# A change to a kernel

A Trainium2 kernel in Tile. Each change is traced through the code before it is run; then its result is given, and at the end why.

## The inputs

The reference program's inputs, by name, type and shape:

~~~text
x: float32 [4, 32, 32, 384]
L0_conv_w_q: float32 [384, 384]
L0_conv_b_q: float32 [384]
L0_conv_w_off0: float32 [3, 3, 64, 384]
L0_conv_b_off0: float32 [384]
L0_conv_ln_g: float32 [384]
L0_conv_ln_b: float32 [384]
L0_conv_w_offp: float32 [64, 2]
L0_conv_w_k: float32 [384, 384]
L0_conv_b_k: float32 [384]
L0_conv_w_v: float32 [384, 384]
L0_conv_b_v: float32 [384]
L0_conv_w_out: float32 [384, 384]
L0_conv_b_out: float32 [384]
L0_conv_rpe: float32 [63, 63, 6]
L1_conv_Wqkv: float32 [384, 1152]
L1_conv_Wg: float32 [384, 384]
L1_conv_bg: float32 [384]
L1_conv_Wconv: float32 [3, 3, 1, 384]
L1_conv_bconv: float32 [384]
L1_conv_Wproj: float32 [384, 384]
L1_conv_sim_alpha: float32 [1]
L1_conv_sim_beta: float32 [1]
L1_conv_group_gamma: float32 [1]
L3_conv_Wv: float32 [384, 384]
L3_conv_bv: float32 [384]
L3_conv_Wa: float32 [384, 81]
L3_conv_ba: float32 [81]
~~~

## The kernel

This version passes the check below. Parts that the changes do not touch are left out, as marked.

~~~python
from contextlib import ExitStack, contextmanager
import numpy as np
import concourse.bass as bass
import concourse.tile as tile
from concourse import mybir
from concourse.masks import make_identity
F32 = mybir.dt.float32
I32 = mybir.dt.int32
AF = mybir.ActivationFunctionType
ALU = mybir.AluOpType
AX = mybir.AxisListType
PSUM = bass.MemoryType.PSUM
DRAM = bass.MemoryType.DRAM
P = 128
NB, HW, C = 4, 32, 384
N = HW * HW
KC = C // P
NJ = N // P
G, GC = 6, 64
NH1, HD1 = 12, 32
M1 = N // 4
PW = HW + 2
NWIN = HW
WIN = HW // 2 + 2
TAB = NWIN + WIN - 1
UP = 2 * TAB - 1
WROW = HW + 4
NSTRIP = HW // 2
STRIP = UP * WROW
SLOTS = N + HW + 2
ROWP = 385
C_BQ, C_BOFF, C_BK, C_BOUT, C_BG, C_BCONV, C_WCONV = range(7)
NCOL = 6 + 9
R_LNG, R_LNB, R_BV0, R_BV3 = 0, C, 2 * C, 3 * C
R_BA = 4 * C
R_WOFFP = R_BA + 81
R_SCAL = R_WOFFP + 2 * GC
NROW = R_SCAL + 3
TRUNK_STEPS, FRONT_STEPS, LEAD = 1109.0, 714.0, 0.1
def bc(ap, axis, n):
    u = ap.unsqueeze(axis)
    shape = list(u.shape)
    shape[axis] = n
    return u.broadcast_to(shape)
class Net:
    def __init__(self, ctx, tc, a):
        self.tc, self.nc, self.a = tc, tc.nc, a
        nc = self.nc
        pool = lambda name, bufs, **kw: ctx.enter_context(
            tc.tile_pool(name=name, bufs=bufs, **kw)
# ... lines 51 to 60 left out
    def nm(self, base):
        self.n += 1
        return f"{base}_{self.n}"
    def ct(self, shape, name, dt=F32):
        return self.const.tile(shape, dt, tag=name, name=name)
    def big(self):
        return self.ps2.tile([P, N], F32, tag="big", name=self.nm("big"))
    def bank(self):
        return self.ps1.tile([P, 512], F32, tag="bank", name=self.nm("bank"))
    def consts(self):
        nc, a = self.nc, self.a
        self.ident = self.ct([P, P], "ident")
        make_identity(nc, self.ident)
        self.ones = self.ct([P, P], "ones")
        nc.gpsimd.memset(self.ones, 1.0)
        self.eps = self.ct([P, 2], "eps")
        for i, v in enumerate((1e-5, 1e-3)):
            nc.gpsimd.memset(self.eps[:, i : i + 1], v)
        self.cols = self.ct([P, KC, NCOL], "cols")
        nc.sync.dma_start(self.cols, a["cols"].rearrange("(k p) v -> p k v", p=P))
        self.boff = self.ct([P, KC, 2], "boff")
        src = a["cols"].rearrange("(k g c) v -> g c k v", g=2, c=GC)
        for g in range(2):
            for h in range(2):
                nc.scalar.dma_start(
                    self.boff[GC * h : GC * (h + 1), :, g], src[g, :, :, C_BOFF]
                )
        self.rows = self.ct([P, NROW], "rows")
# ... lines 89 to 103 left out
        nc.scalar.dma_start(self.wnorm, a["wnorm"].partition_broadcast(P))
        nc.vector.tensor_scalar(self.wnorm, self.wnorm, 0.2, None, ALU.mult)
        self.ref = self.ct([P, 2, NJ], "ref")
        nc.scalar.dma_start(self.ref, a["ref"])
# ... lines 108 to 120 left out
    def col(self, i, k):
        return self.cols[:, k, i : i + 1]
    def windows(self):
        nc, a = self.nc, self.a
        v = nc.vector
        half = self.dram.tile([G, UP, UP], F32, tag="half", name="half")
        self.strips = self.dram.tile([G * NSTRIP * STRIP, 1], F32, tag="strips", name="strips")
        with self.tc.tile_pool(name="tabs", bufs=1) as tp:
            t0 = tp.tile([TAB, G, TAB], F32, tag="t0", name="t0")
            t1 = tp.tile([TAB, G, TAB], F32, tag="t1", name="t1")
# ... lines 131 to 133 left out
            v.tensor_tensor(t1[0:n], t1[0:n], t0[0:n], ALU.add)
            v.tensor_scalar(t1[0:n], t1[0:n], 0.5, None, ALU.mult)
            for i, (t, m) in enumerate(((t0, TAB), (t1, n))):
                u = tp.tile([TAB, G, UP], F32, tag=f"u{i}", name=f"u{i}")
                v.tensor_copy(u[0:m, :, 0::2], t[0:m])
                odd = u[0:m, :, 1::2]
                v.tensor_tensor(odd, t[0:m, :, 0:n], t[0:m, :, 1:TAB], ALU.add)
                v.tensor_scalar(odd, odd, 0.5, None, ALU.mult)
                nc.scalar.dma_start(half[:, i::2, :].rearrange("g r c -> r g c"), u[0:m])
        dst = self.strips.rearrange("(g s r c) o -> g s r (c o)", g=G, s=NSTRIP, c=WROW)
        for g in range(G):
            row = half[g]
            src = bass.AP(row.tensor, row.offset, [[4, NSTRIP], [UP, UP], [1, WROW]])
            nc.scalar.dma_start(dst[g], src)
    def scratch(self):
        self.pairs = []
        for i in range(2):
            t = self.dram.tile([G * SLOTS, 2 * GC], F32, tag=f"pairs{i}", name=f"pairs{i}")
            self.pairs.append(t)
        dram = lambda name, shape: self.dram.tile(shape, F32, tag=name, name=name)
        self.x0 = [dram(f"x0_{i}", [C, N]) for i in range(2)]
# ... lines 155 to 162 left out
        self.skew = [
            self.dram.tile([NJ, P * ROWP], F32, tag=f"skew{i}", name=f"skew{i}")
            for i in range(2)
        ]
    def borders(self):
        nc = self.nc
        zero = self.ct([P, GC], "zero")
        nc.gpsimd.memset(zero, 0.0)
        top, tail = HW + 1, SLOTS - N - 1
        for t in self.pairs:
            v = t.rearrange("(g s) (y c) -> s g y c", g=G, y=2)
            for first, last, y in (
                (0, top, 0), (top + N, SLOTS, 0), (0, 1, 1), (1 + N, SLOTS, 1)
            ):
                nc.scalar.dma_start(v[first:last, :, y, :], bc(zero[0 : last - first], 1, G))
    def weights(self, name, lo=0):
        t = self.wts.tile([P, KC, C], F32, tag="w", name=self.nm("w"))
        src = self.a[name][:, lo : lo + C].rearrange("(k p) d -> p k d", p=P)
        self.nc.sync.dma_start(t, src)
        return t
    def conv_weights(self, k):
        t = self.wts.tile([P, KC, C], F32, tag="w", name=self.nm("w"))
        flat = t.rearrange("p k d -> p (k d)")
        self.nc.sync.dma_start(flat, self.a["w_off"][k * P : (k + 1) * P, :])
        return flat.rearrange("p (t c) -> p t c", t=9)
    def fetch(self, b):
        pass
    def fetch_w(self, name):
        pass
    def load(self):
        pass
    def layer0(self, b):
        if b == 0:
            for _ in self.front.layer0(b):
                pass
            self.done = self.ahead = 0.0
            self.fronts = (w for i in range(1, NB) for w in self.front.layer0(i))
    def layer1(self, b):
        pass
    def layer2(self):
        pass
    def layer3(self, b, out):
        for w in self.trunk.image(b, out):
            self.done += w / TRUNK_STEPS
            while self.ahead < self.done + LEAD:
                self.ahead += next(self.fronts, FRONT_STEPS) / FRONT_STEPS
        assert self.ahead >= min(b + 1, NB - 1)
class Lane:
    def __init__(self, net, side):
        self.net, self.side = net, side
    def __getattr__(self, name):
        return getattr(self.net, name)
    def wt(self, shape, tag, bufs=1, dt=F32):
        return self.work.tile(shape, dt, tag=tag, name=self.nm(tag), bufs=bufs)
    @contextmanager
    def scope(self, name):
        outer = self.__dict__.get("work")
        with self.tc.tile_pool(name=self.nm(name), bufs=1, side=self.side) as self.work:
            yield
        self.work = outer
    def stats(self, mv, x, k):
        v = self.nc.vector
        st = self.stat.tile([P, 2, 6], F32, tag="gn_st", name=self.nm("gn_st"), bufs=2)
        for h in range(2):
            v.bn_stats(st[:, h, :], x[:, k, h * 512 : (h + 1) * 512])
        v.bn_aggr(mv[:, k, :], st.rearrange("p h s -> p (h s)"))
    def moments(self):
        self.stat = self.work
        return self.wt([P, KC, 2], "gn_mv", 2)
    def norm(self, x, out, mv=None):
        nc = self.nc
        if mv is None:
            mv = self.moments()
            for k in range(KC):
                self.stats(mv, x, k)
        gmat = self.weights("gmat")
        near = [[k for k in range(KC) if abs(k - ko) <= 1] for ko in range(KC)]
        def groups(src):
            ps = self.bank()
            for ko in range(KC):
                for ki in near[ko]:
                    nc.tensor.matmul(
                        ps[:, ko : ko + 1],
                        gmat[:, ki, ko * P : (ko + 1) * P],
                        src[:, ki, :],
                        start=ki == near[ko][0],
                        stop=ki == near[ko][-1],
                    )
            return ps[:, 0:KC]
        mean = self.wt([P, KC], "gn_mean")
        nc.vector.tensor_scalar(mean, groups(mv[:, :, 0:1]), 1.0 / 12.0, None, ALU.mult)
        d = self.wt([P, KC, 1], "gn_d")
        d2 = d.rearrange("p k o -> p (k o)")
        m0 = mv[:, :, 0:1].rearrange("p k o -> p (k o)")
        v0 = mv[:, :, 1:2].rearrange("p k o -> p (k o)")
        nc.vector.tensor_tensor(d2, m0, mean, ALU.subtract)
        nc.vector.tensor_tensor(d2, d2, d2, ALU.mult)
        nc.vector.tensor_tensor(d2, d2, v0, ALU.add)
        rstd = self.wt([P, KC], "gn_rstd")
        nc.scalar.activation(
            rstd, groups(d), AF.Sqrt, bias=self.eps[:, 0:1], scale=1.0 / 12.0
        )
        nc.vector.reciprocal(rstd, rstd)
        for k in range(KC):
            src = x[:, k, :]
            if len(out.shape) == 4:
                src = src.rearrange("p (y x) -> p y x", y=HW)
            nc.vector.tensor_scalar(
                out[:, k],
                src,
                mean[:, k : k + 1],
                rstd[:, k : k + 1],
                ALU.subtract,
                ALU.mult,
            )
    def dense_t(self, w, src, ko, lo=0):
        nc = self.nc
        ps = self.big()
        for h in range(2):
            for ki in range(KC):
                if len(src.shape) == 4:
                    mov = src[:, ki, 1 + 16 * h : 17 + 16 * h, 1 : 1 + HW]
                else:
                    mov = src[:, ki, h * 512 : (h + 1) * 512]
                nc.tensor.matmul(
                    ps[:, h * 512 : (h + 1) * 512],
# ... lines 289 to 293 left out
        return ps
    def dense_n(self, src, w, j, lo=0, n=C):
        nc = self.nc
        ps = self.bank()
        for ki in range(KC):
            nc.tensor.matmul(
                ps[:, 0:n],
                src[:, ki, j * P : (j + 1) * P],
                w[:, ki, lo : lo + n],
                start=ki == 0,
                stop=ki == KC - 1,
            )
        return ps[:, 0:n]
class Front(Lane):
    def layer0(self, b):
        nc, v = self.nc, self.nc.vector
        with self.scope("l0"):
# ... lines 311 to 329 left out
            with self.scope("l0c"):
                w = self.weights("w_out")
                for ko in range(KC):
                    rows = slice(ko * P, (ko + 1) * P)
                    x = self.wt([P, N], "res", 2)
                    nc.sync.dma_start(x, self.x0[b % 2][rows, :])
# ... lines 336 to 339 left out
    def positions(self, oall):
        nc, v = self.nc, self.nc.vector
        NC = NJ * G
# ... lines 343 to 361 left out
        def floor(out, q, top):
            v.tensor_copy(qi, q)
            v.tensor_copy(out, qi)
            v.tensor_tensor(gt, out, q, ALU.is_gt)
            v.tensor_tensor(out, out, gt, ALU.subtract)
            v.tensor_scalar(out, out, float(top), 0.0, ALU.min, ALU.max)
        q, qc, fl, al = s("ix_q"), s("ix_qc"), s("ix_fl"), s("ix_al")
        v.tensor_scalar(q, pos, 0.5, None, ALU.add)
        v.tensor_scalar(qc, q, 0.0, float(HW + 1), ALU.max, ALU.min)
        floor(fl, qc, HW)
        v.tensor_tensor(al, q, fl, ALU.subtract)
        v.tensor_scalar(al, al, 0.0, 1.0, ALU.max, ALU.min)
        one = self.wt([P, 2, NC], "ix_one")
        v.tensor_scalar(one, al, -1.0, 1.0, ALU.mult, ALU.add)
        edge = self.wt([P, 2, NC], "ix_edge")
        v.tensor_scalar(edge[:, 0, :], fl[:, 0, :], 1.0, None, ALU.is_ge)
        v.tensor_scalar(edge[:, 1, :], fl[:, 0, :], float(HW - 1), None, ALU.is_le)
        wx = self.wt([P, 2, NC], "ix_wx")
        v.tensor_tensor(wx[:, 0, :], one[:, 0, :], edge[:, 0, :], ALU.mult)
# ... lines 381 to 388 left out
        def index(out, hi, lo, mul, which):
            v.scalar_tensor_tensor(fi2, hi, float(mul), lo, ALU.mult, ALU.add)
            v.tensor_tensor(fi, fi, bc(self.gofs[:, which, :], 1, NJ), ALU.add)
            v.tensor_copy(out, fi2)
# ... lines 393 to 397 left out
        f = self.f
        v.tensor_tensor(f[:, 0], u, fl, ALU.subtract)
        v.tensor_scalar(f[:, 1], f[:, 0], -1.0, 1.0, ALU.mult, ALU.add)
        v.tensor_scalar(q, fl, 0.25, None, ALU.mult)
        floor(qc, q, NSTRIP - 1)
        v.scalar_tensor_tensor(
            fl[:, 0, :], qc[:, 0, :], float(STRIP - 4), fl[:, 0, :], ALU.mult, ALU.add
        )
        index(self.widx[:, 0], fl[:, 1, :], fl[:, 0, :], WROW, 1)
        v.tensor_scalar(fi2, fi2, float(HW // 2 * WROW), None, ALU.add)
        v.tensor_copy(self.widx[:, 1], fi2)
        return w4, sidx
    def inputs0(self, b):
        nc, v = self.nc, self.nc.vector
        pairs = self.pairs[b % 2]
        xin = self.wt([P, NJ, C], "a12", 2)
        src = self.a["x"][b].rearrange("(j p) c -> p j c", p=P)
        for j in range(0, NJ, 2):
            nc.sync.dma_start(xin[:, j : j + 2, :], src[:, j : j + 2, :])
        x = self.wt([P, KC, N], "a12", 2)
        for j in range(NJ):
            ps = self.bank()
            for k in range(KC):
                nc.tensor.transpose(
                    ps[:, k * P : (k + 1) * P], xin[:, j, k * P : (k + 1) * P], self.ident
                )
            nc.scalar.copy(
# ... lines 425 to 434 left out
        for j in range(NJ):
            ps = self.bank()
            for k in range(KC):
                nc.tensor.transpose(
                    ps[:, k * P : (k + 1) * P], xh[:, k, j * P : (j + 1) * P], self.ident
                )
            xn = self.wt([P, C], "xn", 2)
# ... lines 442 to 450 left out
        for ko in range(KC):
            ps = self.dense_t(w, xh, ko)
            nc.scalar.activation(
                qpad[:, ko, 1 : 1 + HW, 1 : 1 + HW],
                ps.rearrange("p (y x) -> p y x", y=HW),
                AF.Identity,
                bias=self.col(C_BQ, ko),
            )
            yield 5
        oT = self.wt([P, KC, 2, N // 2], "a12", 2)
        for k in range(KC):
            ps = self.big().rearrange("p (g n) -> p g n", g=2)
            woff = self.conv_weights(k)
            for t in range(9):
                dy, dx = divmod(t, 3)
                for h in range(2):
                    for g in range(2):
                        ch = slice(GC * g, GC * (g + 1))
                        nc.tensor.matmul(
                            ps[GC * h : GC * (h + 1), g, :],
# ... lines 471 to 475 left out
            for g in range(2):
                nc.scalar.activation(
                    oT[:, k, g, :], ps[:, g, :], AF.Identity, bias=self.boff[:, k, g : g + 1]
                )
            yield 15
        oall = self.wt([P, NJ, C], "a12", 2)
        mv = self.wt([P, NJ, 2], "ln_mv")
        for j in range(NJ // 2):
            ps = self.big()
            for k in range(KC):
                for g in range(2):
                    at = (2 * k + g) * P
                    nc.tensor.transpose(
                        ps[:, at : at + P], oT[:, k, g, j * P : (j + 1) * P], self.ident
                    )
            for h in range(2):
# ... lines 492 to 500 left out
        nc.scalar.activation(
            rstd,
            mv[:, :, 1:2].rearrange("p j o -> p (j o)"),
            AF.Sqrt,
            bias=self.eps[:, 1:2],
        )
        v.reciprocal(rstd, rstd)
        for j in range(NJ):
            v.tensor_scalar(
# ... lines 510 to 512 left out
                rstd[:, j : j + 1],
                ALU.subtract,
                ALU.mult,
            )
# ... lines 517 to 529 left out
        def gather(j):
            gat = self.wt([P, G, 2, 2 * GC], "gat", 3)
            for g in range(G):
                nc.gpsimd.indirect_dma_start(
                    out=gat[:, g].rearrange("p l c -> p (l c)"),
                    out_offset=None,
                    in_=pairs[:, :],
                    in_offset=bass.IndirectOffsetOnAxis(
                        ap=sidx[:, j * G + g : j * G + g + 1], axis=0
                    ),
                )
            return gat
# ... lines 542 to 554 left out
        def turn(j, xs):
            ps = self.bank()
            for k in range(KC):
                t = nc.tensor.transpose(
                    ps[:, k * P : (k + 1) * P], xs[:, k * P : (k + 1) * P], self.ident
                )
                if k == 0:
                    pin(t)
            nc.scalar.copy(
                xsT[:, :, j * P : (j + 1) * P],
                ps[:, 0:C].rearrange("p (k n) -> p k n", k=KC),
            )
# ... lines 567 to 580 left out
        for ko in range(KC):
# ... lines 582 to 590 left out
    def load_keys(self, h):
        rows = slice((h % 2) * GC, (h % 2 + 1) * GC)
        self.nc.sync.dma_start(self.kz[h % 2][rows, :], self.k0[h * GC : (h + 1) * GC, :])
    def head0(self, h, q):
        nc, v = self.nc, self.nc.vector
        f, kz, va = self.f, self.kz[h % 2], self.va
        k, r0 = h // 2, (h % 2) * GC
        rows = slice(r0, r0 + GC)
        other = slice(GC - r0, 2 * GC - r0)
        HH, HN = HW // 2, N // 2
        both = self.qpad[:, k, 1 + HH * q : 1 + HH * (q + 1), 1 : 1 + HW]
# ... lines 602 to 604 left out
        for j in range(NJ):
            c = j * G + h
            win = self.wt([P, (HH + 1) * WROW], "win", 4)
            nc.gpsimd.indirect_dma_start(
                out=win,
                out_offset=None,
                in_=self.strips[:, :],
                in_offset=bass.IndirectOffsetOnAxis(
# ... lines 613 to 617 left out
            z = self.wt([P, HH, HW + 1], "z", 3)
            nc.scalar.activation(z, wv[:, 0:HH, 0 : HW + 1], AF.Copy, scale=sc(1, 1))
            v.scalar_tensor_tensor(
                z, wv[:, 1 : HH + 1, 0 : HW + 1], sc(0, 1), z, ALU.mult, ALU.add
            )
            lg = self.wt([P, HH, HW], "lg", 13)
            nc.scalar.activation(lg, z[:, :, 0:HW], AF.Copy, scale=sc(1, 0))
            v.scalar_tensor_tensor(lg, z[:, :, 1 : HW + 1], sc(0, 0), lg, ALU.mult, ALU.add)
            lf = lg.rearrange("p y x -> p (y x)")
            ps = self.bank()
            nc.tensor.matmul(ps, kz[:, j * P : (j + 1) * P], both, start=True, stop=True)
            v.tensor_tensor(lf, ps, lf, ALU.add)
            logits.append(lf)
            if j == 1:
                v.tensor_tensor(rmax, logits[0], lf, ALU.max)
# ... lines 633 to 635 left out
        NI = HN // P
        ps = self.bank()
        for i in range(NI):
            nc.tensor.transpose(
                ps[:, i * P : (i + 1) * P], rmax[:, i * P : (i + 1) * P], self.ident
            )
        top = self.wt([P, NI], "top", 2)
        v.tensor_reduce(top, ps.rearrange("p (i n) -> p i n", i=NI), AX.X, ALU.max)
        diag = self.wt([P, NI, P], "diag", 1)
        nc.gpsimd.tensor_tensor(diag, bc(self.ident, 1, NI), bc(top, 2, P), ALU.mult)
        ps = self.bank()
        nc.tensor.matmul(
            ps, self.ones, diag.rearrange("p i n -> p (i n)"), start=True, stop=True
        )
        tb = self.wt([P, HN], "tb", 2)
# ... lines 651 to 653 left out
        for j in range(NJ):
            lf = logits[j]
            v.tensor_tensor(lf, lf, tb, ALU.subtract)
            nc.scalar.activation(lf, lf, AF.Exp)
            for out, w in ((rows, va[:, j, h * GC : (h + 1) * GC]), (other, self.ones[:, 0:GC])):
                nc.tensor.matmul(po[out, :], w, lf, start=j == 0, stop=j == NJ - 1)
            if j % 2:
# ... lines 661 to 667 left out
    def over_sums(self, k):
        nc, v = self.nc, self.nc.vector
        t = self.wt([P, 2, NJ], "dens", 2)
        for r in range(2):
            h = 2 * k + r
            nc.sync.dma_start(t[:, r, :], self.den[h].rearrange("o (p i) -> (o p) i", p=P))
        v.reciprocal(t, t)
        for r in range(2):
            h = 2 * k + r
            nc.sync.dma_start(self.rden[h].rearrange("o (p i) -> (o p) i", p=P), t[:, r, :])
        HH, HN = HW // 2, N // 2
# ... lines 679 to 688 left out
class Trunk(Lane):
    def image(self, b, out):
        with self.scope("l1y"):
            self.q4, self.k4 = self.wt([P, N], "q4"), self.wt([P, N], "k4")
            self.xg = self.wt([P, N], "xg")
            yield from self.layer1(b)
            yield from self.layers23(b, out)
    def layer1(self, b):
        with self.scope("l1"):
            self.pair_tiles()
            with self.scope("l1a"):
                yield from self.inputs1(b)
            with self.scope("l1b"):
                self.load_sums(1)
                for p in range(NH1 // 2):
                    yield from self.pair(p)
    def inputs1(self, b):
# ... lines 706 to 714 left out
        for k in range(KC):
            xp = self.wt([P, HW + 1, HW + 1], f"xp{k}")
            nc.gpsimd.memset(xp[:, 0, :], 0.0)
            nc.gpsimd.memset(xp[:, 1:, 0:1], 0.0)
            ps = self.dense_t(w, xh, k)
            nc.scalar.activation(
                xp[:, 1:, 1:],
                ps.rearrange("p (y x) -> p y x", y=HW),
                AF.Identity,
                bias=self.col(C_BG, k),
            )
            acc = raw[:, k, :].rearrange("p (y x) -> p y x", y=HW // 2)
            for t in range(9):
                dy, dx = divmod(t, 3)
                tap = xp[:, dy : dy + HW - 1 : 2, dx : dx + HW - 1 : 2]
                wc = self.col(C_WCONV + t, k)
                if t == 0:
                    v.tensor_scalar(acc, tap, wc, self.col(C_BCONV, k), ALU.mult, ALU.add)
                else:
                    v.scalar_tensor_tensor(acc, tap, wc, acc, ALU.mult, ALU.add)
            pads.append(xp)
            yield 12
        wq, wk = self.weights("Wqkv"), self.weights("Wqkv", C)
        def queries_keys(ko):
            for w, dst in ((wq, self.qd), (wk, self.kd)):
                ps = self.dense_t(w, xh, ko)
                t = self.wt([P, N], "qk", 2)
                if dst is self.qd:
                    nc.scalar.mul(t, ps, HD1**-0.5)
                else:
                    v.tensor_copy(t, ps)
                nc.sync.dma_start(dst[ko * P : (ko + 1) * P, :], t)
        def values(js):
            for j in js:
                ps = self.dense_n(xh, wv, j)
                t = self.wt([P, C], "vn", 2)
                nc.scalar.copy(t, ps)
                nc.sync.dma_start(self.vd[j * P : (j + 1) * P, :], t)
# ... lines 753 to 757 left out
        inv = self.wt([KC * 32, N + M1], "inv")
        psx, psc = self.big(), self.bank()
        for k in range(KC):
            out = slice(32 * k, 32 * k + 32)
            sq = self.wt([P, N + M1], "sq", 2)
            nc.scalar.activation(
                sq[:, 0:N].rearrange("p (y x) -> p y x", y=HW), pads[k][:, 1:, 1:], AF.Square
            )
            nc.scalar.activation(sq[:, N:], raw[:, k, :], AF.Square)
            for ps, src in ((psx[:, 0:512], 0), (psx[:, 512:N], 512), (psc[:, 0:M1], N)):
                nc.tensor.matmul(
                    ps[out, :],
                    self.hsum,
                    sq[:, src : src + ps.shape[-1]],
                    start=True,
                    stop=True,
# ... lines 774 to 779 left out
        for part in (inv[:, 0:512], inv[:, 512:]):
            v.tensor_scalar(part, part, 1e-12, None, ALU.max)
            v.reciprocal(part, part)
        self.sums_step(0, st)
        queries_keys(2)
# ... lines 785 to 790 left out
        for k in range(KC):
            rows, heads = slice(k * P, (k + 1) * P), slice(32 * k, 32 * k + 32)
            ps, pc = self.big(), self.bank()
            for out, lo in ((ps[:, 0:512], 0), (ps[:, 512:N], 512), (pc[:, 0:M1], N)):
                nc.tensor.matmul(
# ... lines 796 to 800 left out
                )
            t = self.wt([P, N + M1], "sq", 2)
            v.tensor_tensor(
                t[:, 0:N].rearrange("p (y x) -> p y x", y=HW),
# ... lines 805 to 821 left out
    def pair_tiles(self):
        nc = self.nc
        self.qks = [[self.wt([P, N], f"{t}{i}") for t in ("qa", "ka")] for i in range(2)]
        self.gc = self.wt([P, M1], "gc")
        for r in range(2):
            rest = slice(64 * r + HD1, 64 * r + 64)
            for qa, ka in self.qks:
                nc.gpsimd.memset(qa[rest, :], 0.0)
                nc.gpsimd.memset(ka[rest, :], 1.0)
            nc.gpsimd.memset(self.xg[rest, :], 0.0)
            nc.gpsimd.memset(self.gc[rest, :], 0.0)
    def load_sums(self, p):
        ch = slice(p * 64, (p + 1) * 64)
        for h in range(2):
            rows = slice(64 * h, 64 * (h + 1))
            self.nc.sync.dma_start(self.q4[rows, :], self.qd[ch, :])
            self.nc.sync.dma_start(self.k4[rows, 0:512], self.kd[ch, h * 512 : (h + 1) * 512])
    def load_pair(self, p):
        for r in range(2):
            c0, r0 = (2 * p + r) * HD1, 64 * r
            for t, src in zip(self.qks[p % 2], (self.qd, self.kd)):
                self.nc.sync.dma_start(t[r0 : r0 + HD1, :], src[c0 : c0 + HD1, :])
    def load_lse(self, p):
        for r in range(2):
            row = 64 * r + HD1
            self.nc.sync.dma_start(
                self.qks[p % 2][0][row : row + 1, :], self.lse[p][r : r + 1, :]
            )
    def load_groups(self, p):
        nc = self.nc
        for r in range(2):
            c0, r0 = (2 * p + r) * HD1, 64 * r
            nc.sync.dma_start(self.xg[r0 : r0 + HD1, :], self.xgd[c0 : c0 + HD1, :])
            nc.sync.dma_start(self.gc[r0 : r0 + HD1, :], self.gcd[c0 : c0 + HD1, :])
    def sums_state(self):
        return [self.wt([P, 2, NJ], t) for t in ("nmax", "den")]
    def sums_step(self, i, st):
        nc, v = self.nc, self.nc.vector
        nmax, den = st
        ps = [self.big() for _ in range(2)]
        for h in range(2):
            for r in range(2):
                c = 2 * h + r
                rows = slice(HD1 * c, HD1 * (c + 1))
                nc.tensor.matmul(
                    ps[r][:, h * 512 : (h + 1) * 512],
# ... lines 868 to 872 left out
        for r in range(2):
            v.tensor_reduce(nmax[:, r, i : i + 1], ps[r], AX.X, ALU.max, negate=True)
            nc.scalar.activation(
                ps[r],
                ps[r],
                AF.Exp,
                bias=nmax[:, r, i : i + 1],
                accum_out=den[:, r, i : i + 1],
            )
    def sums_finish(self, p, st):
        nc, v = self.nc, self.nc.vector
        nmax, den = st
        d = self.wt([P, 2, NJ], "dsum")
        nc.scalar.activation(d, den, AF.Ln)
        v.tensor_tensor(d, nmax, d, ALU.subtract)
        ps = self.bank()
        nc.tensor.transpose(ps[0 : 2 * NJ, 0:P], d.rearrange("p r i -> p (r i)"), self.ident)
        row = self.wt([2 * NJ, P], "lrow")
        nc.scalar.copy(row, ps[0 : 2 * NJ, 0:P])
        nc.sync.dma_start(self.lse[p].rearrange("r (i n) -> (r i) n", i=NJ), row)
    def sims(self, p):
        nc = self.nc
        sim = self.wt([P, 2, 2, N], "sim")
        for h in range(2):
            for m in range(2):
                ps = self.big().rearrange("p (r n) -> p r n", r=2)
                for r in range(2):
                    rows = slice(64 * r, 64 * r + 64)
                    nc.tensor.matmul(
                        ps[:, r, :],
# ... lines 903 to 907 left out
                nc.scalar.activation(
                    sim[:, :, m, h * 512 : (h + 1) * 512],
                    ps,
                    AF.Sigmoid,
                    bias=self.rows[:, R_SCAL + 1 : R_SCAL + 2],
                    scale=self.rows[:, R_SCAL : R_SCAL + 1],
                )
        return sim
    def pair(self, p):
        nc, v = self.nc, self.nc.vector
        st = self.sums_state() if p + 1 < NH1 // 2 else None
        qa, ka = self.qks[p % 2]
        sim = self.sims(p)
        if p == 5:
            for k, t in enumerate((self.q4, self.k4, self.xg[0:64, :])):
                nc.sync.dma_start(t, self.yd[k * P : k * P + t.shape[0], :])
        vn = self.wt([P, NJ, 2 * HD1], "vp", 2)
# ... lines 925 to 934 left out
        def values(j, es, tot):
            rt = self.wt([P, 2], "rt", 2)
            v.scalar_tensor_tensor(rt, tot[:, :, 0], 1e-8, tot[:, :, 1], ALU.add, ALU.add)
            v.reciprocal(rt, rt)
            vs = self.wt([P, 2, HD1], "vs", 2)
            v.tensor_tensor(
                vs, vn[:, j].rearrange("p (r c) -> p r c", r=2), bc(rt, 2, HD1), ALU.mult
            )
            for h in range(2):
                for r in range(2):
                    r0 = HD1 * (2 * h + r)
                    nc.tensor.matmul(
                        av[r0 : r0 + HD1, :],
                        vs[:, r, :],
                        es[h][:, r, :],
                        start=j == 0,
                        stop=j == NJ - 1,
                    )
        for j in range(NJ):
            sg = self.wt([P, 2, 2, P], "sg", 2)
            nc.gpsimd.tensor_scalar(
                sg.rearrange("p r m n -> p (r m) n"),
                sim[:, :, :, j * P : (j + 1) * P].rearrange("p r m n -> p (r m) n"),
                self.gam[:, 0:1],
                1.0,
                ALU.mult,
                ALU.mult,
            )
            tot = self.wt([P, 2, 2], "tot", 2)
            es = []
            for h in range(2):
                cols = slice(h * 512, (h + 1) * 512)
                ps = self.big().rearrange("p (r n) -> p r n", r=2)
                for r in range(2):
                    rows = slice(64 * r, 64 * r + 64)
                    nc.tensor.matmul(
                        ps[:, r, :],
                        ka[rows, j * P : (j + 1) * P],
                        qa[rows, cols],
                        start=True,
                        stop=True,
                    )
                e = self.wt([P, 2, 512], "e", 4)
                nc.scalar.activation(e, ps, AF.Exp)
                es.append(e)
            for h in range(2):
                e = es[h]
                i0, i1 = 4 * h, 4 * h + 4
                mid = min(max(j, i0), i1)
                first = max(j + 1, i0)
                if first < i1:
                    n = i1 - first
                    tag = f"gn{n}" if h == j // 4 else f"gf{j}"
                    keep = self.wt([P, 2, n * P], tag)
                    for i in range(first, i1):
                        kept[j, i] = keep[:, :, (i - first) * P : (i - first + 1) * P]
                for r in range(2):
                    ps = self.bank()
                    for i in range(i0, mid):
                        nc.tensor.transpose(
                            ps[:, (i - i0) * P : (i - i0 + 1) * P], kept[i, j][:, r, :], self.ident
                        )
                    if mid < i1:
                        for m in range(2):
                            nc.tensor.matmul(
                                ps[:, (mid - i0) * P :],
                                sg[:, r, m, :],
                                sim[:, r, m, mid * P : i1 * P],
                                start=m == 0,
                                stop=m == 1,
                            )
                    if first < i1:
                        nc.scalar.copy(keep[:, r, :], ps[:, (first - i0) * P :])
                    v.scalar_tensor_tensor(
                        e[:, r, :], ps, self.gam[:, 1:2], e[:, r, :], ALU.add, ALU.mult,
                        accum_out=tot[:, r, h : h + 1],
                    )
                if h == 0 and st:
                    for i in (0, 1) if j == 0 else (j + 1,):
                        if i < NJ:
                            self.sums_step(i, st)
            if late:
                values(*late.pop())
            late.append((j, es, tot))
            if st and j == NJ - 1:
                self.sums_finish(p + 1, st)
                self.load_lse(p + 1)
                if p + 2 < NH1 // 2:
                    self.load_sums(p + 2)
            yield 14
        values(*late.pop())
        y = self.wt([P, 512], "y")
        nc.scalar.copy(y, av)
        out = self.yd[p * 64 : (p + 1) * 64, :] if p < 5 else self.xg[64:P, :]
        for h in range(2):
            nc.sync.dma_start(out[:, h * 512 : (h + 1) * 512], y[64 * h : 64 * h + 64, :])
    def layers23(self, b, out):
        with self.scope("l23"):
            self.x = self.wt([P, KC, N], "x")
            yield from self.out1(b)
            yield from self.layer2()
            yield from self.layer3(b, out)
    def out1(self, b):
        nc, v = self.nc, self.nc.vector
        for k in range(KC):
            nc.scalar.dma_start(self.x[:, k, :], self.x1[b % 2][k * P : (k + 1) * P, :])
        w = self.weights("Wproj")
        y = (self.q4, self.k4, self.xg)
        self.mv = [self.moments() for _ in range(2)]
        ps = {}
        def part(ko, ks):
            if ko not in ps:
                ps[ko] = self.big()
            for h in range(2):
                for ki in ks:
                    nc.tensor.matmul(
                        ps[ko][:, h * 512 : (h + 1) * 512],
                        w[:, ki, ko * P : (ko + 1) * P],
                        y[ki][:, h * 512 : (h + 1) * 512],
                        start=ki == 0,
                        stop=ki == KC - 1,
                    )
        part(0, (0, 1))
        part(1, (0, 1))
        for ko in range(KC):
            part(ko, (2,) if ko < 2 else (0, 1, 2))
            v.tensor_tensor(self.x[:, ko, :], ps[ko], self.x[:, ko, :], ALU.add)
            self.stats(self.mv[0], self.x, ko)
            yield 6
    def layer2(self):
        nc, v = self.nc, self.nc.vector
        with self.scope("l2"):
            xp = self.wt([P, KC, HW, HW + 4], "xp")
            for lo in (0, HW + 2):
                nc.gpsimd.memset(xp[:, :, :, lo : lo + 2], 0.0)
            self.norm(self.x, xp[:, :, :, 2 : 2 + HW], self.mv[0])
            yield 15
            band = self.weights("band")
            num, den = [], []
            for k in range(KC):
                sq = self.wt([P, HW, HW + 4], "sq", 2)
                nc.scalar.activation(sq, xp[:, k], AF.Square)
                t = self.wt([P, HW, HW + 2], "t")
                d = self.wt([P, HW, HW], "d", KC)
                v.tensor_tensor(t, sq[:, :, 0 : HW + 2], sq[:, :, 1 : HW + 3], ALU.add)
                v.tensor_tensor(d, t[:, :, 0:HW], t[:, :, 2 : HW + 2], ALU.add)
                v.tensor_tensor(d, d, sq[:, :, 4 : HW + 4], ALU.add)
                for lo in (0, HW - 2):
                    e = d[:, :, lo : lo + 2]
                    v.tensor_tensor(e, e, bc(self.wnorm[:, lo : lo + 2], 1, HW), ALU.mult)
                den.append(d.rearrange("p y x -> p (y x)"))
                ps = self.big()
                for h in range(2):
                    for i in range(5):
                        nc.tensor.matmul(
                            ps[:, h * 512 : (h + 1) * 512],
                            self.ident,
                            xp[:, k, 16 * h : 16 * h + 16, i : i + HW],
                            start=i == 0,
                            stop=i == 4,
                        )
                s = self.wt([P, N], "s", KC)
                nc.scalar.activation(s, ps, AF.Square)
                num.append(s)
                yield 12
            def box20(src, ko):
                ps = self.big()
                near = [k for k in range(KC) if abs(k - ko) <= 1]
                for q in range(2):
                    for k in near:
                        nc.tensor.matmul(
                            ps[:, q * 512 : (q + 1) * 512],
                            band[:, k, ko * P : (ko + 1) * P],
                            src[k][:, q * 512 : (q + 1) * 512],
                            start=k == near[0],
                            stop=k == near[-1],
                        )
                return ps
            dns = []
            for ko in range(KC):
                ps = box20(den, ko)
                none = self.wt([P, N], "none", 2)
                v.tensor_scalar(none, ps, 0.0, None, ALU.is_equal)
                dn = self.wt([P, N], "dn", KC)
                v.scalar_tensor_tensor(dn, ps, 5.0, none, ALU.mult, ALU.add)
                x = self.x[:, ko, :]
                nc.gpsimd.tensor_tensor(x, none, x, ALU.add)
                dns.append(dn)
            for ko in range(KC):
                psn, dn, x = box20(num, ko), dns[ko], self.x[:, ko, :]
                v.reciprocal(dn, dn)
                v.tensor_tensor(dn, psn, dn, ALU.mult)
                v.tensor_tensor(x, dn, x, ALU.add)
                self.stats(self.mv[1], self.x, ko)
                yield 14
    def layer3(self, b, out):
        nc, v = self.nc, self.nc.vector
        skew = self.skew[b % 2]
        with self.scope("l3"):
            xh = self.wt([P, KC, N], "xh")
            urow = self.wt([P, NJ, ROWP], "urow")
            nc.gpsimd.memset(urow, 0.0)
            apad = self.wt([81, PW, PW], "apad")
            nc.gpsimd.memset(apad, 0.0)
            w = self.weights("Wv")
            self.norm(self.x, xh, self.mv[1])
            yield 15
            attn = self.wt([P, NJ, 81], "attn")
            for j in range(NJ):
                ps = self.dense_n(xh, self.wa, j, n=81)
                v.tensor_tensor(attn[:, j, :], ps, self.rows[:, R_BA : R_BA + 81], ALU.add)
            av = attn.rearrange("p j (a q) -> p (j a) q", q=9)
            red = self.wt([P, NJ * 9], "red")
            v.tensor_reduce(red, av, AX.X, ALU.max)
            v.tensor_tensor(av, av, bc(red, 2, 9), ALU.subtract)
            af = attn.rearrange("p j a -> p (j a)")
            nc.scalar.activation(af, af, AF.Exp)
            v.tensor_reduce(red, av, AX.X, ALU.add)
            v.reciprocal(red, red)
            v.tensor_tensor(av, av, bc(red, 2, 9), ALU.mult)
            vals = self.wt([P, NJ, C], "vals")
            def values(js):
                for j in js:
                    ps = self.dense_n(xh, w, j)
                    v.tensor_tensor(
                        vals[:, j, :], ps, self.rows[:, R_BV3 : R_BV3 + C], ALU.add
                    )
            values(range(NJ // 2))
            ps = self.big()
            for j in range(NJ):
                nc.tensor.transpose(
                    ps[0:81, j * P : (j + 1) * P], attn[:, j, :], self.ident
                )
            nc.scalar.copy(
                apad[:, 1 : 1 + HW, 1 : 1 + HW],
                ps[0:81, :].rearrange("p (y x) -> p y x", y=HW),
            )
            yield 30
            ps = self.bank()
            nc.vector.memset(ps, 0.0)
            for i in range(5):
                for h in range(2):
                    for odd in range(2):
                        q = 2 * i + odd
                        if q > 8:
                            continue
                        oy, ox = q // 3 - 1, q % 3 - 1
                        y0, x0 = 1 - oy + 16 * h, 1 - ox
                        r0 = 64 * h + 32 * odd
                        nc.tensor.matmul(
                            ps[r0 : r0 + 25, :],
                            self.sel[:, q, :],
                            apad[:, y0 : y0 + 16, x0 : x0 + HW],
                            start=i == 0,
                            stop=q > 6,
                        )
            ut = self.wt([P, N // 2], "ut")
            nc.scalar.copy(ut, ps)
            ps = self.bank()
            for j in range(NJ // 2):
                nc.tensor.transpose(
                    ps[:, j * P : (j + 1) * P], ut[:, j * P : (j + 1) * P], self.ident
                )
            uv = ps.rearrange("p (j h o u) -> p h j o u", h=2, o=2, u=32)
            us = self.wt([P, 2, NJ // 2, 25], "us")
            for h in range(2):
                nc.scalar.copy(us[:, h], uv[:, h, :, 0, 0:25])
                v.tensor_tensor(us[:, h], us[:, h], uv[:, h, :, 1, 0:25], ALU.add)
            us = us.rearrange("p h j u -> p (h j) u")
            yield 20
            mt = self.wt([P, NJ, C], "mt")
            xm = self.xmask.rearrange("p (y x) -> p y x", y=5)
            lo = P - 2 * HW - 2
            for j in range(NJ):
                eng = nc.sync if j % 2 == 0 else nc.scalar
                v.tensor_tensor(
                    urow[:, j, lo : lo + 5 * HW].rearrange("p (y x) -> p y x", y=5)[:, :, 0:5],
                    us[:, j, :].rearrange("p (y x) -> p y x", y=5),
                    xm,
                    ALU.mult,
                )
                eng.dma_start(skew[j].rearrange("(p c) -> p c", p=P), urow[:, j, :])
                row = skew[j]
                eng.dma_start(
                    mt[:, j, :], bass.AP(row.tensor, row.offset, [[C, P], [1, C]])
                )
            values(range(NJ // 2, NJ))
            ys = []
            for i in range(NJ):
                pt = self.big()
                for k in range(KC):
                    nc.tensor.transpose(
                        pt[:, k * P : (k + 1) * P], self.x[:, k, i * P : (i + 1) * P], self.ident
                    )
                y = self.wt([P, C], "y", NJ)
                nc.scalar.copy(y, pt[:, 0:C])
                ys.append(y)
            yield 20
            for i in range(NJ):
                ps = self.bank()
                near = [j for j in range(NJ) if abs(i - j) <= 1]
                for j in near:
                    c0 = P * (i - j) + P
                    nc.tensor.matmul(
                        ps[:, 0:C],
                        mt[:, j, c0 : c0 + P],
                        vals[:, j, :],
                        start=j == near[0],
                        stop=j == near[-1],
                    )
                y = ys[i]
                v.tensor_tensor(y, ps[:, 0:C], y, ALU.add)
                nc.sync.dma_start(out[i * P : (i + 1) * P, :], y)
                yield 4
def layouts(i):
    f32 = lambda t: np.ascontiguousarray(t, dtype=np.float32)
    d = {"x": f32(i["x"].reshape(NB, N, C))}
    for name in ("w_q", "w_k", "w_v", "w_out"):
        d[name] = f32(i["L0_conv_" + name])
    for name in ("Wqkv", "Wg", "Wproj"):
        d[name] = f32(i["L1_conv_" + name])
    for name in ("Wv", "Wa"):
        d[name] = f32(i["L3_conv_" + name])
    vec = [i["L0_conv_" + n] for n in ("b_q", "b_off0", "b_k", "b_out")]
    vec += [i["L1_conv_" + n] for n in ("bg", "bconv")]
    d["cols"] = f32(
        np.concatenate([np.stack(vec, 1), i["L1_conv_Wconv"].reshape(9, C).T], 1)
    )
    d["rows"] = f32(
        np.concatenate(
# ... lines 1265 to 1278 left out
    c = np.arange(C)
    d["gmat"] = f32(c[:, None] // 12 == c[None, :] // 12)
    d["band"] = f32((c[:, None] >= c[None, :] - 10) & (c[:, None] <= c[None, :] + 9))
    p = np.arange(P)
    d["blk"] = f32(p[:, None] // HD1 == p[None, :] // HD1)
    x = np.arange(HW)
    d["wnorm"] = f32([np.sum(np.abs(x - k) <= 2) for k in range(HW)])
# ... lines 1286 to 1288 left out
    e = np.arange(-2, 3)
    ok = ((p % HW)[:, None] + e >= 0) & ((p % HW)[:, None] + e < HW)
    d["xmask"] = f32(np.broadcast_to(ok[:, None, :], (P, 5, 5)).reshape(P, 25))
    sel = np.zeros((9, 9, 9, 25), np.float32)
    for a in range(9):
# ... lines 1294 to 1298 left out
def kernel(**inputs):
# ... lines 1300 to 1303 left out
    a = {
        k: nc.dram_tensor(f"in_{k}", v.shape, F32, kind="ExternalInput").ap()
        for k, v in arrays.items()
    }
    out = nc.dram_tensor("out_0", (NB, N, C), F32, kind="ExternalOutput").ap()
# ... lines 1309 to 1323 left out
~~~

## The check

Each version is built for the chip and then run in the instruction-level simulator with its race detector on. The run must end, and the outputs must be finite and agree with the reference within bounds. A version can fail by a data race, a semaphore race, a deadlock, NaN or inf, wrong values, a read of memory that it has not written, or a refusal by the build. The simulator fills memory that was never written with NaN and refuses most reads of bytes that still belong to an earlier tile. Tile gives a tile its slot at its first write; tiles of one tag take their slots in the order in which the code first writes them, while other ready work may be reordered; a deadlock over slots is found when the kernel is built.

## Change 1, to the kernel above

~~~diff
--- before.py
+++ after.py
@@ -1071,10 +1071,28 @@
             yield 15
             band = self.weights("band")
             num, den = [], []
-            for k in range(KC):
-                sq = self.wt([P, HW, HW + 4], "sq", 2)
+            def squares(k):
+                sq = self.wt([P, HW, HW + 4], "sq", 3)
                 nc.scalar.activation(sq, xp[:, k], AF.Square)
-                t = self.wt([P, HW, HW + 2], "t")
+                two = self.wt([P, HW, HW + 2], "t", 2)
+                v.tensor_tensor(two, xp[:, k, :, 0 : HW + 2], xp[:, k, :, 1 : HW + 3], ALU.add)
+                ps = self.big()
+                for h in range(2):
+                    rows = slice(16 * h, 16 * h + 16)
+                    for i, src in enumerate(
+                        (two[:, rows, 0:HW], two[:, rows, 2 : 2 + HW], xp[:, k, rows, 4 : 4 + HW])
+                    ):
+                        nc.tensor.matmul(
+                            ps[:, h * 512 : (h + 1) * 512],
+                            self.ident,
+                            src,
+                            start=i == 0,
+                            stop=i == 2,
+                        )
+                s = self.wt([P, N], "s", KC)
+                nc.scalar.activation(s, ps, AF.Square)
+                num.append(s)
+                t = self.wt([P, HW, HW + 2], "t", 2)
                 d = self.wt([P, HW, HW], "d", KC)
                 v.tensor_tensor(t, sq[:, :, 0 : HW + 2], sq[:, :, 1 : HW + 3], ALU.add)
                 v.tensor_tensor(d, t[:, :, 0:HW], t[:, :, 2 : HW + 2], ALU.add)
@@ -1083,20 +1101,6 @@
                     e = d[:, :, lo : lo + 2]
                     v.tensor_tensor(e, e, bc(self.wnorm[:, lo : lo + 2], 1, HW), ALU.mult)
                 den.append(d.rearrange("p y x -> p (y x)"))
-                ps = self.big()
-                for h in range(2):
-                    for i in range(5):
-                        nc.tensor.matmul(
-                            ps[:, h * 512 : (h + 1) * 512],
-                            self.ident,
-                            xp[:, k, 16 * h : 16 * h + 16, i : i + HW],
-                            start=i == 0,
-                            stop=i == 4,
-                        )
-                s = self.wt([P, N], "s", KC)
-                nc.scalar.activation(s, ps, AF.Square)
-                num.append(s)
-                yield 12
             def box20(src, ko):
                 ps = self.big()
                 near = [k for k in range(KC) if abs(k - ko) <= 1]
@@ -1111,22 +1115,35 @@
                         )
                 return ps
             dns = []
-            for ko in range(KC):
+            def denominator(ko):
                 ps = box20(den, ko)
-                none = self.wt([P, N], "none", 2)
-                v.tensor_scalar(none, ps, 0.0, None, ALU.is_equal)
-                dn = self.wt([P, N], "dn", KC)
+                none = self.wt([P, HW * (HW + 4)], "sq", 3)[:, 0:N]
+                nc.scalar.activation(none, ps, AF.Relu, bias=self.ones[:, 0:1], scale=-3e38)
+                dn = self.wt([P, N], "dn", 2)
                 v.scalar_tensor_tensor(dn, ps, 5.0, none, ALU.mult, ALU.add)
                 x = self.x[:, ko, :]
                 nc.gpsimd.tensor_tensor(x, none, x, ALU.add)
-                dns.append(dn)
+                r = xp[:, ko].rearrange("p y x -> p (y x)")[:, 0:N]
+                nc.scalar.activation(r, dn, AF.Ln)
+                nc.scalar.activation(r, r, AF.Exp, scale=-1.0)
+                v.tensor_tensor(dn, dn, r, ALU.mult)
+                v.scalar_tensor_tensor(r, dn, 2.0, r, ALU.subtract, ALU.mult)
+                dns.append(r)
+            squares(0)
+            yield 10
+            squares(1)
+            denominator(0)
+            yield 16
+            squares(2)
+            denominator(1)
+            yield 16
+            denominator(2)
             for ko in range(KC):
                 psn, dn, x = box20(num, ko), dns[ko], self.x[:, ko, :]
-                v.reciprocal(dn, dn)
                 v.tensor_tensor(dn, psn, dn, ALU.mult)
-                v.tensor_tensor(x, dn, x, ALU.add)
+                v.tensor_tensor(x, x, dn, ALU.subtract)
                 self.stats(self.mv[1], self.x, ko)
-                yield 14
+                yield 12
     def layer3(self, b, out):
         nc, v = self.nc, self.nc.vector
         skew = self.skew[b % 2]
~~~

### Trace

1. Hunks in the diff's order.
 - The first hunk turns the `for k` loop into `squares(k)`. Tag `sq` goes from 2 to 3 slots and `t` from 1 to 2. A tile `two` [P,32,34] joins tag `t`. The five identity matmuls per half become three, and the `big` tile `ps` and tile `s` move ahead of `t` and `d`.
 - The second hunk removes the old matmul block and its `yield 12`.
 - The third hunk makes `denominator(ko)`. `none` now comes from tag `sq`, is sliced to N and is made by a Relu on ScalarE. `dn` drops from 3 slots to 2. `r` is a view over `xp[:, ko]`, filled by Ln and Exp and refined on VectorE.
 - The call sequence, the yields and the final sign also change: `reciprocal` goes, and `x` becomes `x - dn`.

2. Do the three matmuls give the same five-tap sum? `two` at column c is xp[c]+xp[c+1], for c from 0 to 33. Its second input `1 : HW + 3` ends at 35, within the row of 36. `two[:, rows, 0:HW]` gives taps 0 and 1, `two[:, rows, 2 : 2 + HW]` gives taps 2 and 3 up to column 33, and `xp[:, k, rows, 4 : 4 + HW]` gives tap 4 up to column 35. All five taps appear once. For h=0 rows are 0 to 15, and for h=1 they are 16 to 31, so each moving operand has 16*32 = 512 columns.

3. Accumulation in PSUM. Each half is one 2 KiB bank: columns 0 to 511, then 512 to 1023. `start=i == 0` clears that bank's bits and writes, i=1 adds, and i=2 adds and stops. The halves run one after another in different banks, so neither clears the other's bits. The Trainium skill's page "PSUM — Partial Sum Buffer" confines the clear to the output's bank and the quadrants written. The group is sound.

4. Are the operands of `two` written? The memsets fill columns 0,1 and 34,35 of every k, and `self.norm(self.x, xp[:, :, :, 2 : 2 + HW], ...)` fills the other columns for all three k before `squares(0)`. Nothing reads unwritten bytes here.

5. Slots of tag `t`. The write order is two0, t0, two1, t1, two2, t2. two1 takes two0's slot, free once the PE matmuls of k=0 have read it, or t0's, free once the `d` additions have read it. The matmuls need only a `big` slot, whose earlier tiles have readers traced earlier. t1 likewise takes whichever of the two slots is free. two2 and t2 repeat this. No wait points at a later instruction.

6. Slots of tag `sq`. The order is sq0, sq1, none0, sq2, none1, none2, over three slots. sq2 needs one of sq0, sq1 or none0 free. sq0 is last read by the `d` addition in `squares(0)`. none0 is last read by the GpSimd addition into x, already traced. At the end, none1 and none2 follow sq1 and none0, also finished. Nothing retained holds an `sq` tile, since `den` keeps `d` and `num` keeps `s`, each with 3 slots for 3 tiles.

7. `dn` has 2 slots for three tiles, and `dns` used to keep all three. Now `dns.append(r)` stores the `xp` view. dn0 is last read by `v.scalar_tensor_tensor(r, dn, 2.0, r, ...)` in `denominator(0)`, so dn2 can take its slot. The question of a live tile squeezed out closes on that append.

8. Shape of `none`: the tile is [P, 32*36] = [P,1152] and `[:, 0:N]` takes 1024 contiguous elements. The Relu writes all 1024 before VectorE and GpSimd read them. The tail of 128 is read by nobody. The slot size equals that of `sq`, 4608 bytes.

9. Does `r` destroy values of `xp` still needed? `xp[:, ko]` is a full contiguous block with row step 36 and width 36, so the flattening is regular and 0:1024 lies within 1152.
 - `denominator(0)` overwrites xp[:,0]. Its readers are the Square, the `two` addition and the tap-4 matmuls of `squares(0)`, all traced before.
 - `squares(2)` comes after `denominator(0)` but reads only xp[:,2].
 - `denominator(1)` overwrites xp[:,1], last read in `squares(1)`, and `denominator(2)` overwrites xp[:,2], last read in `squares(2)`.
 The views are of the same tile, so the Ln write orders after those reads by tracked write-after-read dependencies. The later `box20(num, ko)` reads `s`, `band` and no `xp`.

10. Does `box20(den, ko)` find its list entries? For ko=0, near is [0,1], and den has two entries after `squares(1)`. For ko=1, near is [0,1,2], and `squares(2)` precedes it. For ko=2, near is [1,2]. In the final loop `num` has three entries. All indices exist.

11. The Relu. It computes relu(-3e38*ps + 1). With ps = 0 the result is 1. With normalised data, ps is a sum over about 20 channels and 5 taps, say 100, and the product is beyond fp32 range, so the affine value is -inf. Does that become NaN? The bias is the finite 1.0 from `self.ones[:, 0:1]`, and -inf + 1 stays -inf. The Relu of it is 0. ps cannot be negative beyond rounding, as `den` is sums of squares with positive weights and `band` is 0/1. An infinite weight would give 0*inf, but -3e38 is finite in fp32, and zero times it is zero. A Relu formed as x times a mask would yield NaN; the Trainium skill does not state Relu's special result at -inf. The written value is 0 by the function's definition.

12. The reciprocal. dn = 5ps + none is positive. r0 = exp(-ln dn), about 1/dn. Then dn becomes dn*r0 = 1+e, and r becomes (dn-2)*r0 = -(1-e)*r0, the negated Newton step. The relative error is about e squared. With dn = 500 and e = 1e-4, the residue is about 1e-8. A coarse table is therefore repaired. In the last loop, `dn` = psn*r = -num/den, and `v.tensor_tensor(x, x, dn, ALU.subtract)` adds num/den. The sign agrees with the old addition.

13. Operand legality. ScalarE and VectorE read PSUM fp32. The VectorE instructions with `ps` have it as the only PSUM tensor. GpSimd sees only `none` and `x`, both in SBUF. All outputs are fp32. ScalarE's Relu and VectorE's multiply-add both read the `ps` banks, but the second also needs `none`, so it waits for the Relu. In-place Ln to Exp to multiply on `r` is a tracked chain from ScalarE to VectorE.

14. x updates: GpSimd adds `none` into x[:,ko], and the final loop's VectorE subtract reads and writes the same region, ordered by the tile's dependency. `self.stats` then reads it on VectorE behind a tracked dependency.

15. Space per partition: before, sq 9216 + t 4352 + none 8192 + dn 12288 = 34048 bytes. After, sq 13824 + t 8704 + dn 8192 = 30720 bytes. The scope shrinks. PSUM tags are unchanged.

16. The schedule assert. Old weights were 15 + 36 + 42 = 93, and new ones are 15 + 10 + 16 + 16 + 36 = 93. The trunk total of 1109 is unaffected. In `layer2` no `big` tile with later readers is held across a yield: in `squares` and `denominator` every `ps` is consumed before return. The interleaved front work cannot be caught there between a held slot and its release.

17. Weighing: no step reached a fault. The riskiest new access is the write of `r` over `xp[:, ko]`, closed by the call order, which puts `squares(ko)` before `denominator(ko)`, and by tracking on one tile. The remaining doubt is the overflow to -inf inside the Relu. The forecast is that the version passes.

Verdict before the run: it passes the check (chance of passing: 86 in 100).

### Result

The version produced NaN or inf.

~~~text
NonfiniteError: dt.float32@big_2112_9102_set:[[1024, 128], [1, 1024]]_scaled_and_biased has 131072 nonfinite elements, 100%
~~~

## Trying a fix

Step 11 derives the overflow and dismisses it. The message names that intermediate: `_scaled_and_biased`, a [128, 1024] `big` tile, 131072 of 131072 nonfinite. The Relu's `scale=-3e38` sets it off. The product must stay finite for every `ps`, yet fall below -1 for ordinary nonzero sums; a smaller scale supplies both.

~~~diff
--- before.py
+++ after.py
@@ -1119,5 +1119,5 @@
                 ps = box20(den, ko)
                 none = self.wt([P, HW * (HW + 4)], "sq", 3)[:, 0:N]
-                nc.scalar.activation(none, ps, AF.Relu, bias=self.ones[:, 0:1], scale=-3e38)
+                nc.scalar.activation(none, ps, AF.Relu, bias=self.ones[:, 0:1], scale=-1e30)
                 dn = self.wt([P, N], "dn", 2)
                 v.scalar_tensor_tensor(dn, ps, 5.0, none, ALU.mult, ALU.add)
~~~

With `scale=-1e30` the affine value stays finite for `ps` below about 3e8, and Relu gives 0 from 1e-30 up and 1 at exact zero. Sums of normalised squares should lie well inside that range. No tile, slot or order changes. The remaining risk is a fault behind this one, in the unreached Ln, Exp and Newton chain or its precision; its arithmetic and sign hold on paper, so passing is likely. Chance of passing: 90 in 100.

The patched version passed the check.

The pass confirms that `scale=-1e30` removes the refusal and that the Ln, Exp and Newton chain keeps the outputs within bounds in the simulator; the patched version was not run on a chip. It cures the overflow on this data and gives up no part of the change. The try's "finite for every `ps`" is met only up to about 3.4e8, and a sum between 0 and 1e-30 would give a fractional mask. The printed code shows no second place to mend.

## Why change 1 failed

ScalarE forms `scale * in + bias` in fp32 before the function, as the Trainium skill's "ScalarE: Activation LUTs" states. The fp32 maximum is about 3.4e38, so with `scale=-3e38` any `ps` above about 1.13 gives -inf. `ps` sums squares of normalised data over about 20 channels and a spatial window, so its ordinary values are far larger.

The rule that decides the case comes from the message: the simulator refuses a nonfinite affine result, whatever the function makes of it. It reports the value before Relu, not the written `none`. It does not say which `ko`; likely the first. Before the change, `v.tensor_scalar(none, ps, 0.0, None, ALU.is_equal)` compared `ps` with zero directly and had no large product.

On the chip, not run: the same page says that ±Inf after the affine selects a per-function constant. For Relu it would likely be 0, and the mask then correct; that was not tested.

The trace in hindsight. Step 11 went wrong. It computed the overflow correctly ("the affine value is -inf") and then closed on "The Relu of it is 0". It assumed that only the written output had to be finite, and asked whether -inf becomes NaN instead of whether an infinity on the way is itself refused. The check lists NaN or inf among its failures beside wrong values. The step's own sample `ps` of 100 gives a product near -3e40.

Step 17 listed the overflow as the remaining doubt but named the overwrite of `xp` as the riskiest access. The pass of the patched version agrees with steps 5 to 10, 12, 15 and 16, whose slot, order, sign, space and yield sums recount correctly.

To carry over. When a change gives an activation a large scale or bias, for a mask or for anything else, bound `scale * in + bias` over the real input range: an fp32 overflow before the function fails this check even where the function would turn it into a finite value.
